# A change to a kernel

A Trainium2 kernel in raw Bass. Each change is traced through the code before it is run; then its result is given, and at the end why.

## The inputs

From the reference program:

~~~python
kernel_name = 'mk_xattn_seq_d1_seqx_r2_1ab7d9'
_drawn_inputs = setup_inputs
def setup_inputs(seed: int=0):
    np.random.seed(seed)
    _w = jnp.asarray
    def _rec_inputs():
        import jax
        import jax.numpy as jnp
        _rk = jax.random.key(seed)
        x = -0.000125 + 0.9999 * jax.random.normal(jax.random.fold_in(_rk, 1), (4, 1024, 1024), jnp.float32)
        _lenS = 1024 - jax.random.randint(jax.random.fold_in(_rk, 7), (4,), 0, max(1, 1024 // 4) + 1, jnp.int32)
        _lenS2 = 2048 - jax.random.randint(jax.random.fold_in(_rk, 8), (4,), 0, max(1, 2048 // 4) + 1, jnp.int32)
        _ctx_1024P = jax.random.normal(jax.random.fold_in(_rk, 11), (4, 16, 512), jnp.float32)
        _ctx_1024c = jax.random.dirichlet(jax.random.fold_in(_rk, 511), 0.3 * jnp.ones((16,), jnp.float32), (4, 2048))
        _ctx_1024t = jnp.einsum('bsk,bkd->bsd', _ctx_1024c, _ctx_1024P)
        _ctx_1024t = _ctx_1024t * jax.lax.rsqrt(jnp.mean(jnp.square(_ctx_1024t)) + 1e-12) * 0.953939
        ctx_1024 = 4.13588e-05 + 0.999923 * (_ctx_1024t + 0.3 * jax.random.normal(jax.random.fold_in(_rk, 611), (4, 2048, 512), jnp.float32))
        return (x, ctx_1024)
    x, ctx_1024 = _rec_inputs()
    def _L0_xattn_setup():
        import jax, jax.numpy as jnp
        import numpy as np
        EPS = 1e-06
        def _rmsnorm(x, w):
            var = jnp.mean(jnp.square(x), axis=-1, keepdims=True)
            return x * jax.lax.rsqrt(var + EPS) * w
        key = jax.random.key(seed)
        ks = jax.random.split(key, 6)
        B, N, M = (4, 2048, 1024)
        d_model, memory_dim = (1024, 512)
        hidden_states = jax.random.normal(ks[0], (B, N, d_model), dtype=jnp.float32)
        memory = jax.random.normal(ks[1], (B, M, memory_dim), dtype=jnp.float32)
        W_mem = jax.random.normal(ks[2], (d_model, memory_dim), dtype=jnp.float32) / np.sqrt(memory_dim)
        W_gate = jax.random.normal(ks[3], (d_model, 2 * d_model), dtype=jnp.float32) / np.sqrt(2 * d_model)
        b_gate = jax.random.normal(ks[4], (d_model,), dtype=jnp.float32) * 0.01
        norm_w = jnp.ones((d_model,), dtype=jnp.float32)
        return {'hidden_states': hidden_states, 'memory': memory, 'W_mem': W_mem, 'W_gate': W_gate, 'b_gate': b_gate, 'norm_w': norm_w}
    _L0_xattn_all = _L0_xattn_setup()
    _L0_xattn_in = {k: v for k, v in _L0_xattn_all.items() if k in ('W_mem', 'W_gate', 'b_gate', 'norm_w')}
    del _L0_xattn_all
    return {'x': x, 'ctx_1024': ctx_1024, 'L0_xattn_W_mem': _L0_xattn_in['W_mem'], 'L0_xattn_W_gate': _L0_xattn_in['W_gate'], 'L0_xattn_b_gate': _L0_xattn_in['b_gate'], 'L0_xattn_norm_w': _L0_xattn_in['norm_w']}
def setup_inputs(seed=0):
    import zlib
    import numpy as np
    out = dict(_drawn_inputs(seed))
    spreads = {'L0_xattn_norm_w': (1.0, 0.2)}
    factors = {'L0_xattn_b_gate': 50.71}
    for name, (base, spread) in spreads.items():
        noise = np.random.default_rng([zlib.crc32(name.encode()), seed]).standard_normal(out[name].shape)
        drawn = base * np.exp(spread * noise) if base else spread * noise
        out[name] = jnp.asarray(drawn.astype(out[name].dtype))
    for name, factor in factors.items():
        out[name] = (out[name] * factor).astype(out[name].dtype)
    return out
~~~

## The kernel

This version passes the check below. Parts that the changes do not touch are left out, as marked.

~~~python
from contextlib import ExitStack
import concourse.bass as bass
from concourse import mybir
ALU = mybir.AluOpType
ACT = mybir.ActivationFunctionType
AX_X = mybir.AxisListType.X
F32 = mybir.dt.float32
F32R = mybir.dt.float32r
P = 128
NQ = 4
SQ = 32
BANK = 512
# ... lines 13 to 15 left out
def build(nc, x, mem, w_mem, w_gate, b_gate, norm_w, out):
    NB, N, D = x.shape
    _, M, C = mem.shape
# ... lines 19 to 22 left out
    UPB = N // P
# ... lines 24 to 41 left out
    with ExitStack() as ctx:
# ... lines 43 to 101 left out
        GPB, LPB, PPB, HM = UPB, 6, UPB // 2, M // 2
# ... lines 103 to 156 left out
        def gemm(b, h, k):
            return GPB * b + PPB * h + k
        def gemm_of(b, h, pair):
            return [gemm(b, h, k) for k in range(PPB) if pair_of(b, h, k) == pair][0]
# ... lines 161 to 164 left out
        def left_set(L):
            b, l = divmod(L, LPB)
            return (l + 1) % 2 if b == 0 or l >= PPB else l % 2
        def left_pair(L):
            b, l = divmod(L, LPB)
            return l if l < PPB else pair_of(b, 1, l - 2)
# ... lines 171 to 189 left out
        def am_unit(b, i):
            return UPB * b + 2 * (PPB - 1 - i // 2) + i % 2
# ... lines 192 to 300 left out
        def _(sp):
# ... lines 302 to 447 left out
            def load_px(b, i):
# ... lines 449 to 451 left out
                elif i == 1:
# ... lines 453 to 458 left out
                for h in range(2):
                    G = gemm_of(b, h, PPB - 1 - i // 2)
# ... lines 461 to 612 left out
        def _(pool):
# ... lines 614 to 616 left out
            def w_sums(H, *ids):
                b11, b21, b12, b22, t1, t2, t3, t4 = w_blocks(H)
                for n in ids:
# ... lines 620 to 625 left out
                    elif n == 2:
                        pool.wait_ge(mt_sum, 4 * H + 1)
                        a, b, dst = b22, t1, t2
                    elif n == 3:
# ... lines 630 to 646 left out
            def q_lo(L, *ids):
                for n in ids:
# ... lines 649 to 714 left out
        def _(act):
# ... lines 716 to 806 left out
            def w_hi_of(H, *ids):
                for n in ids:
                    if n in (2, 3, 5, 7):
                        act.wait_ge(mt_sum, 4 * H + {2: 1, 3: 2, 5: 3, 7: 4}[n])
                    elif H == HG:
                        act.wait_ge(wc_loaded, 16 * 4)
                    else:
                        act.wait_ge(mt_t, 4 * w_turn(H) + {1: 1, 4: 2, 6: 4}[n])
                    if H == 0:
                        act.wait_ge(z_prod, LAST_PAIR + (1, 1, 2, 2, 4, 6, 6)[n - 1])
                    elif H == 1:
                        act.wait_ge(z_prod, LAST_PAIR + NPROD)
                    elif H % 2 == 0:
                        act.wait_ge(s_prod[n], GPB * (H // 2))
                    else:
                        act.wait_ge(av_done, (UPB * (H // 2) - 1) * MB + (n - 1) // 2 + 1)
                    nc.scalar.copy(c_w[w_region(H)][n - 1][:, HI].rearrange("p t n -> p (t n)"), w_product(H, n)
                                   ).then_inc(mt_hi, 1)
            def q_hi(L, *ids):
                b, l = divmod(L, LPB)
                for n in ids:
                    if n == 1:
                        act.wait_ge(uq_loaded[L % 2], 16 * (L // 2 + 1))
                    elif n == 2:
                        act.wait_ge(uq_sum, 4 * (L + 1))
                    last_use = s_prod[(4, 5, 7)[n - 1]]
                    if b == 0 and l < 2:
                        act.wait_ge(z_prod, LAST_PAIR + ((2, 4, 4), (5, 5, 5))[l][n - 1])
                    elif l == 0:
                        if n < 3:
                            act.wait_ge(last_use, GPB * b)
                        else:
                            act.wait_ge(av_done, UPB * b * MB)
                    elif l == 1:
                        act.wait_ge(av_done, UPB * b * MB - (3, 1, 0)[n - 1])
                    elif l == 2 and n == 2 and b > 0:
                        act.wait_ge(av_done, UPB * b * MB)
                    else:
                        act.wait_ge(last_use, GPB * b + (0, 0, 1, 2, 5, 6)[l])
                    nc.scalar.copy(left_group(L, n)[:, HI], q_group(L, n)).then_inc(uq_hi, 1)
            def mn_hi_of(b, g):
                act.wait_ge(mn_loaded[g], (b + 1) * (16 * NQ))
                for n in (2 * g + 1, 2 * g + 2):
                    if n <= NPROD:
                        act.wait_ge(s_prod[n], gemm(b, 0, PPB - 1) + 1)
                nc.scalar.copy(b_mn(b)[:, g, HI].rearrange("p s c -> p (s c)"), b_in[g]).then_inc(mn_hi, 1)
            def seed_b(b, h, k):
                act.wait_ge(s_prod[1], gemm(b, h, k) + 1)
                _, _, s_cb, _ = s_bank[k % 2]
                if b == 0 and h == 0 and k == 0:
                    act.wait_ge(z_ev, (NPAIR - 1) * NEV + EV_C21)
                if b > 0 and h == 0 and k == 0:
                    act.wait_ge(pt_ready, UPB * b * MB)
                nc.scalar.copy(s_cb, s_bank[k % 2][0]).then_inc(copy_b, 1)
            def keep_22(b, h, k):
                G = gemm(b, h, k)
                act.wait_ge(s_prod[2], G + 1)
                if G >= 2:
                    act.wait_ge(p_stored[k % 2][1], 16 * (G // 2))
                if G == 0:
                    act.wait_ge(uq_ready, 3)
                if b > 0 and h == 0 and k == 0:
                    act.wait_ge(pt_t, UPB * b * MB)
                if b > 0 and h == 0 and k == 1:
                    act.wait_ge(mt_t, 4 * (2 * b + 2))
                nc.scalar.copy(quad(s_out[k % 2], 1, 1), s_bank[k % 2][3]).then_inc(copy_22, 1)
            def keep_12(b, h, k):
                G = gemm(b, h, k)
                act.wait_ge(s_prod[3], G + 1)
                if G >= 2:
                    act.wait_ge(p_stored[k % 2][0], 16 * (G // 2))
                nc.scalar.copy(quad(s_out[k % 2], 0, 1), s_bank[k % 2][0]).then_inc(copy_12, 1)
            def exps(b, h, k, u):
                act.wait_ge(neg_ready[u], gemm(b, h, k) + 1)
                unit = 2 * pair_of(b, h, k) + u
                nc.scalar.activation(unit_tile(s_out[k % 2], u), bank_pair[2 * (k % 2) + 1 - u][:], ACT.Exp,
                                     bias=neg_max[:, UPB * h + unit:UPB * h + unit + 1], scale=SCALE,
                                     accum_out=half_sum[:, UPB * h + unit:UPB * h + unit + 1]).then_inc(exp_done[u], 1)
            def scores_act(b, h, k, fill):
                seed_b(b, h, k)
                keep_22(b, h, k)
                fill(0)
                keep_12(b, h, k)
                if k:
                    exps(b, h, k - 1, 1)
                elif h:
# ... lines 893 to 899 stand in the diff
                if i > 0:
                    act.wait_ge(av_done, (A - 1) * MB + g + 1)
                elif g < MB - 1:
                    act.wait_ge(s_prod[5], GPB * (b + 1) - 1)
                else:
                    act.wait_ge(s_prod[7], GPB * (b + 1))
                nc.scalar.copy(b_pt(HI, g), ps_t[g % 2]).then_inc(pt_hi, 1)
            def weight_exp(b, i):
                Q = PPB * b + i // 2
                act.wait_ge(wt_diff, Q + 1)
                lo = 2 * (PPB - 1 - i // 2)
                nc.scalar.activation(weight[:, lo:lo + 2], weight[:, lo:lo + 2], ACT.Exp, scale=SCALE
                                     ).then_inc(wt_exp, 1)
            def first_half(b, i):
                A = UPB * b + i
                act.wait_ge(av_done, A * MB + 2)
                act.wait_ge(wt_step, NWT * (PPB * b + i // 2 + 1))
                if A > 0:
                    act.wait_ge(am_stored, 64 * A)
                col = 3 * UPB + am_unit(0, i)
# ... lines 920 to 930 stand in the diff
                    pt_hi_of(b, i + 1, 1)
                late()
                if following:
# ... lines 934 to 955 stand in the diff
            def fill_second(b, k):
# ... lines 957 to 980 stand in the diff
                        w_hi_of(H + 2, 5, 6, 7)
                return early
            def fill_late(b, i):
                def late():
                    if i == UPB - 2 and b < NB - 1:
                        q_hi(LPB * (b + 1), 1, 2)
                return late
            for b in range(NB):
                for k in range(PPB):
                    scores_act(b, 0, k, fill_first(b, k))
                for k in range(PPB):
                    scores_act(b, 1, k, fill_second(b, k))
                for i in range(UPB - 1):
                    products_act(b, i, fill_early(b, i), fill_late(b, i))
                if b < NB - 1:
                    products_act(b, UPB - 1, following=False)
            pt_hi_of(NB - 1, UPB - 1, 3)
            w_hi_of(HC, 1, 2)
            act.wait_ge(ca_t, 2)
            split_at(0, 1, 0)
            act.wait_ge(ca_sum, 4)
            split_at(0, 2, 0)
            first_half(NB - 1, UPB - 1)
            w_hi_of(HC, 3, 4, 5, 6, 7)
            def seed_z(p):
                act.wait_ge(gz_prod, p * NPROD + 1)
                nc.scalar.copy(zb[:], za[:]).then_inc(gz_seed, 1)
            def gate(p, par, u, h, ev):
                act.wait_ge(gz_ev, p * NGEV + ev)
                v = quad(c_gate[par], u, h)
                nc.scalar.activation(v, v, ACT.Sigmoid).then_inc(gate_done, 1)
            def copy_c(p, product, dst, ps):
                act.wait_ge(gc_prod, p * NPROD + product)
                nc.scalar.copy(dst, ps[:]).then_inc(gc_copy, 1)
            def square(p, par, u, wait=True):
                act.wait_ge(fused_done, p * 2 + (u + 1))
                if u or wait:
                    act.wait_ge(sq_done, p * 2 + u)
                nc.scalar.activation(c_square, unit_tile(c_u[par], u), ACT.Square, scale=float(D) ** -0.5,
                                     accum_out=sq_mean[:, u:u + 1]
                                     ).then_inc(sq_done, 1)
            def pair_act(p, par, i=None, following=True):
                seed_z(p)
                square(p - 1, 1 - par, 0, wait=i is not None)
                square(p - 1, 1 - par, 1)
                copy_c(p, 1, cb[:], ca)
                if following:
                    act.wait_ge(gc_prod, p * NPROD)
                    act.wait_ge(ca_t, p * 2 + 4)
                    split_at(1 - par, 1, 1)
                gate(p, par, 0, 0, Z11)
                if i is not None:
                    act.wait_ge(out_stored[par][1], i * 16)
                copy_c(p, 2, quad(c_u[par], 1, 1), cf)
                if following:
                    act.wait_ge(ca_sum, p * 4 + 8)
                    split_at(1 - par, 2, 1)
                gate(p, par, 1, 1, Z22)
                if i is not None:
                    act.wait_ge(out_stored[par][0], i * 16)
                copy_c(p, 3, quad(c_u[par], 0, 1), ca)
                if following:
                    split_at(1 - par, 3, 1)
                gate(p, par, 0, 1, Z12)
                gate(p, par, 1, 0, Z21)
            act.wait_ge(av_done, NUNIT * MB)
            split_at(0, 3, 0)
            seed_z(0)
            gate(0, 0, 0, 0, Z11)
            copy_c(0, 1, cb[:], ca)
            gate(0, 0, 1, 1, Z22)
            act.wait_ge(mt_ready, NPROD * (HC + 1))
            copy_c(0, 2, quad(c_u[0], 1, 1), cf)
            copy_c(0, 3, quad(c_u[0], 0, 1), ca)
            act.wait_ge(ca_t, 4)
            split_at(1, 1, 1)
            gate(0, 0, 0, 1, Z12)
            act.wait_ge(ca_sum, 8)
            split_at(1, 2, 1)
            split_at(1, 3, 1)
# ... lines 1061 to 1073 left out
        def _(dve):
# ... lines 1075 to 1186 left out
            def z_split_first(*ids):
                for i in ids:
# ... lines 1189 to 1283 left out
            def w_transpose(H, j, halves=(0, 1)):
                t = w_turn(H)
                dve.wait_ge(mt_loaded[j], (t + 1) * (16 * NQ))
                src = raw_of(H, j).rearrange("p (b t j) -> p t b j", t=CT, j=SQ)
                for kh in halves:
                    if H == 0:
                        dve.wait_ge(z_ready, NPROD * (NPAIR - 1) + ((2, NPROD - 1), (NPROD, NPROD))[j][kh])
                    else:
                        dve.wait_ge(mt_ready, NPROD * H)
                    if H == 1 and j == 0 and kh == 1:
                        dve.wait_ge(uq_ready, 3)
                    if H == 1 and j == 1:
                        dve.wait_ge(mt_t, 4 * t + 2)
                    if H % 2 == 0 and H > 0:
                        dve.wait_ge(mn_ready, MB * (H // 2))
                    nc.vector.transpose(w_blocks(H)[2 * j + kh].rearrange("p (t b i) -> p t b i", t=CH, i=SQ),
                                        src[:, CH * kh:CH * (kh + 1)]).then_inc(mt_t, 1)
            def w_lo(H, *ids):
                for n in ids:
                    dve.wait_ge(mt_hi, NPROD * H + n)
                    w = c_w[w_region(H)][n - 1]
                    minus_hi(w[:, LO].rearrange("p t n -> p (t n)"), w_product(H, n),
                             w[:, HI].rearrange("p t n -> p (t n)")).then_inc(mt_ready, 1)
            def mn_lo(b, g):
                dve.wait_ge(mn_hi, b * MB + g + 1)
                minus_hi(b_mn(b)[:, g, LO].rearrange("p s c -> p (s c)"), b_in[g],
                         b_mn(b)[:, g, HI].rearrange("p s c -> p (s c)")).then_inc(mn_ready, 1)
            def unit_max(b, h, k, u):
                G, unit = gemm(b, h, k), 2 * pair_of(b, h, k) + u
                col = UPB * h + unit
                nc.vector.reduce_max(half_max[:, col:col + 1], bank_pair[2 * (k % 2) + 1 - u][:], AX_X
                                     ).then_inc(max_done[u], 1)
                dve.wait_ge(max_done[u], G + 1)
                m = half_max[:, col:col + 1]
                if h:
                    nc.vector.tensor_tensor(run_max[:, unit:unit + 1], m, half_max[:, unit:unit + 1], ALU.max
                                            ).then_inc(run_done[u], 1)
                    dve.wait_ge(run_done[u], PPB * b + k + 1)
                    m = run_max[:, unit:unit + 1]
                nc.vector.tensor_scalar(neg_max[:, col:col + 1], m, -SCALE, None, ALU.mult).then_inc(neg_ready[u], 1)
            def close_0(b, h, k):
                G = gemm(b, h, k)
                dve.wait_ge(s_prod[6], G + 1)
                dve.wait_ge(copy_12, G + 1)
                s_cf = s_bank[k % 2][3]
                nc.vector.tensor_tensor(s_cf, s_cf, quad(s_out[k % 2], 0, 1), ALU.add).then_inc(add_12, 1)
                dve.wait_ge(add_12, G + 1)
                dve.wait_ge(s_prod[4], G + 1)
                unit_max(b, h, k, 0)
            def add_last(b, h, k):
                G = gemm(b, h, k)
                dve.wait_ge(s_prod[5], G + 1)
                dve.wait_ge(copy_22, G + 1)
                s_ca, s_cx, _, _ = s_bank[k % 2]
                nc.vector.tensor_tensor(s_cx, s_ca, quad(s_out[k % 2], 1, 1), ALU.add).then_inc(add_22, 1)
            def close_1(b, h, k):
                G = gemm(b, h, k)
                dve.wait_ge(s_prod[7], G + 1)
                dve.wait_ge(add_22, G + 1)
                unit_max(b, h, k, 1)
            def scores_dve(b, h, k, fill):
                before = (b, h, k - 1) if k else (b, 0, PPB - 1) if h else None
                if before is not None:
                    add_last(*before)
                fill(0)
                if before is not None:
                    close_1(*before)
                fill(1)
                close_0(b, h, k)
                fill(2)
            def pt_transpose(b, i, g):
                A = UPB * b + i
                if g % 2 == 0:
                    dve.wait_ge(px_loaded[i % 2][g // 2], (A // 2 + 1) * (16 * NQ))
                if i == 0 and g < 2:
                    dve.wait_ge(exp_done[0], GPB * (b + 1) - 1)
                else:
                    dve.wait_ge(pt_ready, A * MB + g - 1)
                v = b_px(i)[:, HM * (g // 2):HM * (g // 2 + 1)].rearrange("p (b k j) -> p k b j", b=TPB, j=SQ)
                nc.vector.transpose(ps_t[g % 2].rearrange("p (k b i) -> p k b i", k=TPB, i=SQ),
                                    v[:, TPB * (g % 2):TPB * (g % 2 + 1)]).then_inc(pt_t, 1)
            def pt_lo_of(b, i, g):
                dve.wait_ge(pt_hi, (UPB * b + i) * MB + g + 1)
                minus_hi(b_pt(LO, g), ps_t[g % 2], b_pt(HI, g)).then_inc(pt_ready, 1)
            def weights_of_halves(b, i):
                Q, lo = PPB * b + i // 2, 2 * (PPB - 1 - i // 2)
                w, total, inverse, scaled = (weight[:, UPB * n + lo:UPB * n + lo + 2] for n in range(4))
                nc.vector.tensor_tensor(w, half_max[:, lo:lo + 2], run_max[:, lo:lo + 2], ALU.subtract
                                        ).then_inc(wt_diff, 1)
                dve.wait_ge(wt_exp, Q + 1)
                for u in range(2):
                    dve.wait_ge(exp_done[u], gemm_of(b, 1, PPB - 1 - i // 2) + 1)
                nc.vector.tensor_tensor(total, w, half_sum[:, lo:lo + 2], ALU.mult).then_inc(wt_step, 1)
                dve.wait_ge(wt_step, NWT * Q + 1)
                nc.vector.tensor_tensor(total, total, half_sum[:, UPB + lo:UPB + lo + 2], ALU.add).then_inc(wt_step, 1)
                dve.wait_ge(wt_step, NWT * Q + 2)
                nc.vector.reciprocal(inverse, total).then_inc(wt_step, 1)
                dve.wait_ge(wt_step, NWT * Q + 3)
                nc.vector.tensor_tensor(scaled, w, inverse, ALU.mult).then_inc(wt_step, 1)
            def join_halves(b, i):
                A, col = UPB * b + i, 2 * UPB + am_unit(0, i)
                dve.wait_ge(av_done, A * MB + MB)
                dve.wait_ge(first_part, A + 1)
# ... lines 1387 to 1405 stand in the diff
            def block_op(dst, a, b, op, signal):
                nc.vector.tensor_tensor(dst, a, b, op).then_inc(signal, 1)
            def transpose_am(p, src, tile=1):
                dve.wait_ge(ain_loaded, (p + 1) * 32)
                for u in range(2):
                    transpose_blocks(atf(tile)[:, C * u:C * (u + 1)], src[u], CT).then_inc(ca_t, 1)
            def sums_of_am(p, tile=1):
                a11, a12, a21, a22, s1, s3, s2, s4 = atf_block(tile)
                dve.wait_ge(ca_t, p * 2 + 2)
                block_op(s1, a21, a22, ALU.add, ca_sum)
                block_op(s3, a11, a21, ALU.subtract, ca_sum)
                dve.wait_ge(ca_sum, p * 4 + 1)
                block_op(s2, s1, a11, ALU.subtract, ca_sum)
                dve.wait_ge(ca_sum, p * 4 + 3)
                block_op(s4, a12, s2, ALU.subtract, ca_sum)
            def split_at(p, n, par, tile=1):
                dve.wait_ge(ca_hi, p * NGROUP + n)
                group = (at_12, at_s, at_22)[n - 1][par]
                minus_hi(group[:, LO], atf_group(tile, n), group[:, HI]).then_inc(ca_ready, 1)
            c_ain_units = [c_ain[:, C * u:C * (u + 1)] for u in range(2)]
            def gate_part(p, par, product, ps, u, h, opened=0):
                dve.wait_ge(gz_prod, p * NPROD + product)
                if opened:
                    dve.wait_ge(gz_ev, p * NGEV + opened)
                v = quad(c_gate[par], u, h)
                nc.vector.tensor_tensor(v, ps[:], v, ALU.add).then_inc(gz_ev, 1)
            def context_part(p, par, product, copied, ps, u, h):
                dve.wait_ge(gc_prod, p * NPROD + product)
                dve.wait_ge(gc_copy, p * 3 + copied)
                v = quad(c_u[par], u, h)
                nc.vector.tensor_tensor(v, ps[:], v, ALU.add).then_inc(gc_ev, 1)
            def gated(p, par, u, h, src, product=0, opened=0):
                if product:
                    dve.wait_ge(gc_prod, p * NPROD + product)
                if opened:
                    dve.wait_ge(gc_ev, p * NGEV + opened)
                dve.wait_ge(gate_done, p * 4 + GATE[u, h])
                nc.vector.tensor_tensor(quad(c_u[par], u, h), src, quad(c_gate[par], u, h), ALU.mult
                                        ).then_inc(gc_ev, 1)
            def scale(p, par, u):
                dve.wait_ge(rstd_done, p * 2 + (u + 1))
                v = unit_tile(c_u[par], u)
                nc.vector.scalar_tensor_tensor(out=v, in0=v, scalar=rstd[:, u:u + 1], in1=c_nw, op0=ALU.mult,
                                               op1=ALU.mult).then_inc(out_ready, 1)
            def residual_unit(p, par, u):
                dve.wait_ge(xres_loaded, p * 16 + 16)
                dve.wait_ge(gc_ev, p * NGEV + (U12, U21)[u])
                v = unit_tile(c_u[par], u)
                nc.vector.tensor_tensor(v, v, unit_tile(c_xres, u), ALU.add).then_inc(fused_done, 1)
            def pair_c(p, par, i=None, following=True):
                gated(p - 1, 1 - par, 1, 0, ca[:], product=7)
                residual_unit(p - 1, 1 - par, 1)
                dve.wait_ge(zx_loaded[par], (1 if i is None else i + 1) * 16)
                gate_part(p, par, 2, zf, 1, 1)
                gate_part(p, par, 3, za, 0, 1)
                if following:
                    transpose_am(p + 1, c_ain_units)
                gate_part(p, par, 4, zb, 0, 0)
                if following:
                    sums_of_am(p + 1)
                gate_part(p, par, 5, za, 1, 1, Z22_OPEN)
                if following:
                    split_at(p + 1, 1, 1 - par)
                scale(p - 1, 1 - par, 0)
                gate_part(p, par, 6, zf, 0, 1, Z12_OPEN)
                if following:
                    split_at(p + 1, 2, 1 - par)
                else:
                    scale(p - 1, 1 - par, 1)
                if i is not None:
                    dve.wait_ge(out_stored[par][0], i * 16)
                gated(p, par, 0, 0, cb[:], product=4)
                if not following:
                    residual(0, 0, U11)
                gate_part(p, par, 7, za, 1, 0)
                if following:
                    split_at(p + 1, 3, 1 - par)
                    scale(p - 1, 1 - par, 1)
                context_part(p, par, 5, COPY_22, ca, 1, 1)
                if following:
                    context_part(p, par, 6, COPY_12, cf, 0, 1)
                gated(p, par, 1, 1, quad(c_u[par], 1, 1), opened=U22_OPEN)
                if not following:
                    residual(1, 1, U22 - 1)
                    context_part(p, par, 6, COPY_12, cf, 0, 1)
                gated(p, par, 0, 1, quad(c_u[par], 0, 1), opened=U12_OPEN if following else U12_OPEN + 1)
                if following:
                    residual_unit(p, par, 0)
            LP = NPAIR - 1
            def residual(u, h, count):
                v = quad(c_u[1], u, h)
                dve.wait_ge(xres_loaded, NPAIR * 16)
                dve.wait_ge(gc_ev, LP * NGEV + count)
                nc.vector.tensor_tensor(v, v, quad(c_xres, u, h), ALU.add).then_inc(fused_done, 1)
            def block_first(i):
                if i == 2:
                    w_transpose(0, 0, (0,))
                if i == 6:
                    w_transpose(0, 0, (1,))
            def memory_first(i):
                if i == 0:
                    w_transpose(0, 1)
                if i == 1:
                    w_lo(0, 1)
                if i == 2:
                    w_lo(0, 2)
                if i == 3:
                    w_lo(0, 3, 4)
            pair_dve(NPAIR - 2, after=False, between=block_first)
            pair_dve(NPAIR - 1, following=False, after=False, between=memory_first)
            def fill_first(b, k):
                H = 2 * b
# ... lines 1518 to 1526 stand in the diff
                            w_lo(1, 2)
                        if k == 3 and n == 1:
                            w_lo(1, 3, 4)
                    elif k > 0 and n < 2:
                        w_lo(H + 1, 2 * k - 1 + n)
                return fill
            def fill_second(b, k):
                H = 2 * b
                def fill(n):
                    if k == 0 and n == 0:
# ... lines 1537 to 1543 stand in the diff
                        pt_transpose(b, 0, 1)
                    if k == 3 and n == 1:
# ... lines 1546 to 1561 stand in the diff
                        w_lo(H + 2, 7)
                    if i == 6:
                        w_transpose(H + 3, 1)
                return early
            def fill_late(b, i):
                H = 2 * b
                def late():
                    if i in (2, 3, 4):
                        w_lo(H + 2, 2 * i - 3, 2 * i - 2)
                    if i == 5:
                        w_transpose(H + 3, 0)
                return late
            for b in range(NB):
                for k in range(PPB):
                    scores_dve(b, 0, k, fill_first(b, k))
                for k in range(PPB):
                    scores_dve(b, 1, k, fill_second(b, k))
                add_last(b, 1, PPB - 1)
                for i in range(UPB - 1):
                    products_dve(b, i, fill_early(b, i), fill_late(b, i))
                if b < NB - 1:
                    products_dve(b, UPB - 1, following=False)
                    join_halves(b, UPB - 1)
            LU = NB - 1, UPB - 1
            pt_lo_of(*LU, 3)
            join_halves(NB - 1, UPB - 2)
            transpose_am(0, c_ain0, 0)
            sums_of_am(0, 0)
            w_lo(HC, 1, 2)
            split_at(0, 1, 0, 0)
            split_at(0, 2, 0, 0)
            w_lo(HC, 3, 4)
            join_halves(*LU)
            w_lo(HC, 5, 6)
            dve.wait_ge(zx_loaded[0], 16)
            gate_part(0, 0, 2, zf, 1, 1)
            split_at(0, 3, 0, 0)
            gate_part(0, 0, 3, za, 0, 1)
            w_lo(HC, 7)
            gate_part(0, 0, 4, zb, 0, 0)
            gate_part(0, 0, 5, za, 1, 1, Z22_OPEN)
            gate_part(0, 0, 6, zf, 0, 1, Z12_OPEN)
            gate_part(0, 0, 7, za, 1, 0)
            dve.wait_ge(mt_ready, NPROD * (HC + 1))
            transpose_am(1, c_ain_units)
            gated(0, 0, 0, 0, cb[:], product=4)
            sums_of_am(1)
            split_at(1, 1, 1)
            context_part(0, 0, 5, COPY_22, ca, 1, 1)
            split_at(1, 2, 1)
            split_at(1, 3, 1)
            context_part(0, 0, 6, COPY_12, cf, 0, 1)
            gated(0, 0, 1, 1, quad(c_u[0], 1, 1), opened=U22_OPEN)
            gated(0, 0, 0, 1, quad(c_u[0], 0, 1), opened=U12_OPEN)
            residual_unit(0, 0, 0)
            dve.wait_ge(nw_loaded, 16)
            pair_c(1, 1)
            with dve.Fori(1, NPAIR // 2 - 1) as i:
                for par in range(2):
                    pair_c(i * 2 + par, par, i)
            pair_c(LP - 1, 0, NPAIR // 2 - 1)
            pair_c(LP, 1, NPAIR // 2 - 1, following=False)
            residual(0, 1, U12)
            gated(LP, 1, 1, 0, ca[:], product=7)
            residual(1, 0, U21)
            v = quad(c_u[1], 1, 0)
            dve.wait_ge(fused_done, 2 * LP + 4)
            dve.wait_ge(sq_done, LP * 2 + 3)
            nc.vector.tensor_tensor_reduce(out=quad(c_gate[0], 1, 0), in0=v, in1=v, scale=1.0 / D, scalar=0.0,
                                           op0=ALU.mult, op1=ALU.add, accum_out=sum_part[:, 2:3]).then_inc(sq_done, 1)
            scale(LP, 1, 0)
            dve.wait_ge(rstd_done, NUNIT)
            for h in (1, 0):
                v = quad(c_u[1], 1, h)
                nc.vector.scalar_tensor_tensor(out=v, in0=v, scalar=rstd[:, 1:2], in1=c_nw[:, BANK * h:BANK * (h + 1)],
                                               op0=ALU.mult, op1=ALU.mult).then_inc(out_ready, 1)
        @block.tensor
        def _(pe):
            def product(dst, lhs, rhs, first, last):
                for n, (a, b) in enumerate(PASSES):
# ... lines 1642 to 1728 left out
            def score_product(b, h, k, n):
# ... lines 1730 to 1735 left out
                if n == 1:
                    if b == 0 and h == 0 and k == 0:
                        pe.wait_ge(z_ev, (NPAIR - 1) * NEV + EV_S3)
                    elif h == 0 and k < 2:
# ... lines 1740 to 1743 left out
                if n == 2:
                    if b == 0 and h == 0 and k == 0:
                        pe.wait_ge(z_ev, NPAIR * NEV)
                    elif h == 0 and k < 2:
# ... lines 1748 to 1762 left out
            def scores(b, h, k):
# ... lines 1764 to 1767 left out
                elif h:
                    score_product(b, 0, PPB - 1, 7)
# ... lines 1770 to 1785 left out
            for b in range(NB):
                for h in range(2):
                    for k in range(PPB):
                        scores(b, h, k)
                for i in range(UPB):
                    for g in range(MB):
                        with_memory(b, i, g)
                        if i == 0 and g == 0:
                            score_product(b, 1, PPB - 1, 7)
# ... lines 1795 to 1819 left out
            def context_product(p, par, n, first=False):
# ... lines 1821 to 1824 left out
                elif n == 1:
# ... lines 1826 to 1870 left out
~~~

## The check

Each version is built for the chip and then run in the instruction-level simulator with its race detector on. The run must end, and the outputs must be finite and agree with the reference within bounds. A version can fail by a data race, a semaphore race, a deadlock, NaN or inf, wrong values, a read of memory that it has not written, or a refusal by the build. The simulator fills memory that was never written with NaN and refuses most reads of bytes that still belong to an earlier tile.

## Change 1, to the kernel above

~~~diff
--- before.py
+++ after.py
@@ -893,7 +893,6 @@
                     exps(b, 0, PPB - 1, 1)
                 fill(1)
                 exps(b, h, k, 0)
-                fill(2)
             def pt_hi_of(b, i, g):
                 A = UPB * b + i
                 act.wait_ge(pt_t, A * MB + g + 1)
@@ -920,11 +919,17 @@
                 nc.scalar.activation(am_out[:], am_bank[i % 2][0], ACT.Copy, scale=weight[:, col:col + 1]
                                      ).then_inc(first_part, 1)
             def products_act(b, i, early=lambda: None, late=lambda: None, following=True):
+                if i == 0:
+                    pt_hi_of(b, 0, 2)
                 pt_hi_of(b, i, 3)
+                if i == 0:
+                    pt_hi_of(b, 1, 0)
                 if i % 2 == 0:
                     weight_exp(b, i)
+                if i == 0:
+                    exps(b, 1, PPB - 1, 1)
                 early()
-                if following:
+                if following and i > 0:
                     pt_hi_of(b, i + 1, 0)
                 first_half(b, i)
                 if following:
@@ -934,22 +939,24 @@
                     pt_hi_of(b, i + 1, 2)
             w_hi_of(0, 1, 2, 3, 4)
             q_hi(0, 1, 2, 3)
-            w_hi_of(0, 5, 6, 7)
+            w_hi_of(0, 5, 6)
             def fill_first(b, k):
                 H, L = 2 * b, LPB * b
                 def fill(n):
                     if b == 0:
+                        if k == 0 and n == 1:
+                            w_hi_of(0, 7)
                         if k < 3:
-                            q_hi(L + k + 1, *((1, 2), (3,), ())[n])
-                        ids = ((), (), (1,)), ((), (), ()), ((), (), (2,)), ((3,), (4, 5), (6, 7))
-                        ids = {0: ((), (), ()), 1: ((), (), (1,)), 2: ((), (), (2,)), 3: ((3,), (4, 5), (6, 7))}[k]
-                        w_hi_of(H + 1, *ids[n])
+                            q_hi(L + k + 1, *((1, 2), (3,))[n])
+                        if k > 0:
+                            w_hi_of(H + 1, *(((), (1,)), ((), (2,)), ((3,), (4, 5)))[k - 1][n])
                         return
                     if k == 0 and n == 0:
                         q_hi(L, 3)
                     if k < 3:
-                        q_hi(L + k + 1, *((1, 2), (3,), ())[n])
-                        w_hi_of(H + 1, *((), (2 * k + 1,), (2 * k + 2,))[n])
+                        q_hi(L + k + 1, *((1, 2), (3,))[n])
+                        if n == 1:
+                            w_hi_of(H + 1, 2 * k + 1, 2 * k + 2)
                     elif n == 0:
                         w_hi_of(H + 1, 7)
                 return fill
@@ -957,24 +964,21 @@
                 L = LPB * b
                 def fill(n):
                     if k in (1, 2):
-                        q_hi(L + 3 + k, *((1, 2), (3,), ())[n])
-                        if n == 2:
+                        q_hi(L + 3 + k, *((1, 2), (3,))[n])
+                        if n == 1:
                             mn_hi_of(b, k + 1)
-                    elif k == 0 and n != 1:
-                        mn_hi_of(b, n // 2)
-                    elif k == 3 and n == 0:
-                        pt_hi_of(b, 0, 0)
-                        pt_hi_of(b, 0, 1)
-                    elif k == 3 and n == 2:
-                        pt_hi_of(b, 0, 2)
+                    elif k == 0:
+                        if b == 0 and n == 0:
+                            w_hi_of(1, 6, 7)
+                        mn_hi_of(b, n)
+                    else:
+                        pt_hi_of(b, 0, n)
                 return fill
             def split_at(par, n, p):
                 nc.scalar.copy((at_12, at_s, at_22)[n - 1][par][:, HI], atf_group(p, n)).then_inc(ca_hi, 1)
             def fill_early(b, i):
                 H = 2 * b
                 def early():
-                    if i == 0:
-                        exps(b, 1, PPB - 1, 1)
                     if i in (2, 3):
                         w_hi_of(H + 2, 2 * i - 3, 2 * i - 2)
                     if i == 4:
@@ -1387,19 +1391,29 @@
                 nc.vector.scalar_tensor_tensor(out=am_out[:], in0=am_bank[i % 2][1], scalar=weight[:, col:col + 1],
                                                in1=am_out[:], op0=ALU.mult, op1=ALU.add).then_inc(am_ready, 1)
             def products_dve(b, i, early=lambda: None, late=lambda: None, following=True):
+                if i == 0:
+                    pt_transpose(b, 0, 3)
+                    pt_lo_of(b, 0, 2)
+                    mn_lo(b, 3)
+                    pt_transpose(b, 1, 0)
+                    close_1(b, 1, PPB - 1)
                 pt_lo_of(b, i, 3)
                 if i > 0:
                     join_halves(b, i - 1)
                 if i % 2 == 0:
                     weights_of_halves(b, i)
-                early()
+                if i > 0:
+                    early()
                 if following:
-                    pt_transpose(b, i + 1, 0)
+                    if i > 0:
+                        pt_transpose(b, i + 1, 0)
                     pt_transpose(b, i + 1, 1)
                     pt_lo_of(b, i + 1, 0)
                     pt_transpose(b, i + 1, 2)
                     pt_lo_of(b, i + 1, 1)
                     pt_transpose(b, i + 1, 3)
+                if i == 0:
+                    early()
                 late()
                 if following:
                     pt_lo_of(b, i + 1, 2)
@@ -1518,9 +1532,11 @@
                 def fill(n):
                     if b == 0:
                         if k == 0 and n == 0:
-                            w_lo(0, 5, 6, 7)
+                            w_lo(0, 5, 6)
                         if k < 2 and n == 1:
                             w_transpose(1, k)
+                        if k == 0 and n == 2:
+                            w_lo(0, 7)
                         if k == 2 and n == 0:
                             w_lo(1, 1)
                         if k == 3 and n == 0:
@@ -1537,7 +1553,7 @@
                         w_lo(H + 1, *((5, 6, 7) if b == 0 else (7,)))
                     if k == 0 and n == 1:
                         mn_lo(b, 0)
-                    if k in (1, 2) and n == 0:
+                    if k in (1, 2) and n == 1:
                         mn_lo(b, k)
                     if k == 3 and n == 0:
                         pt_transpose(b, 0, 0)
@@ -1546,16 +1562,10 @@
                         pt_lo_of(b, 0, 0)
                         pt_transpose(b, 0, 2)
                         pt_lo_of(b, 0, 1)
-                    if k == 3 and n == 2:
-                        pt_transpose(b, 0, 3)
-                        pt_lo_of(b, 0, 2)
                 return fill
             def fill_early(b, i):
                 H = 2 * b
                 def early():
-                    if i == 0:
-                        mn_lo(b, 3)
-                        close_1(b, 1, PPB - 1)
                     if b < NB - 1 and i < 2:
                         w_transpose(H + 2, i)
                     if i == 5:
~~~

### Trace

**Step 1. The hunks in order.**
- `scores_act`: drops `fill(2)` on the Scalar queue.
- `products_act`: at i == 0, adds `pt_hi_of(b,0,2)` and `pt_hi_of(b,1,0)`. It also takes `exps(b,1,PPB-1,1)` in from `fill_early`. Touches `ps_t`, `b_pt(HI)`, `pt_hi`, `exp_done[1]`.
- Scalar prologue: `w_hi_of(0,5,6,7)` becomes `(0,5,6)`. Touches `mt_hi`.
- Scalar `fill_first`: product 7 of H = 0 goes to k = 0, n = 1, and the H = 1 splits are redistributed.
- Scalar `fill_second`: gains `w_hi_of(1,6,7)`. Its `mn_hi_of` and `pt_hi_of` calls sit in slots 0 and 1.
- `products_dve`: at i == 0, two transposes, `pt_lo_of(b,0,2)`, `mn_lo(b,3)` and `close_1` come first, and `early()` comes late.
- Vector `fill_first`: k = 0, n = 0 becomes `w_lo(0,5,6)`, and `w_lo(0,7)` moves to k = 0, n = 2. Touches `mt_ready`.
- Vector `fill_second` and `fill_early`: `mn_lo(b,k)` goes to n = 1, and the k = 3, n = 2 and i = 0 work is removed.

**Step 2. Constants.** N = 1024 gives `UPB` = 8, `PPB` = 4, `GPB` = 8. M = 2048 and the use of g = 0..3 give `MB` = 4. `NPROD` has its definition left out. `w_hi_of` and `w_lo` run n = 1..7 per H, and `w_lo` waits `mt_hi >= NPROD * H + n`. The gate code also uses products up to 7 with `p * NPROD + product`. `NPROD` is therefore 7.

**Step 3. `mt_hi` on Scalar, b = 0.** The prologue makes n = 1..4, then 5 and 6, so `mt_hi` = 6. `scores_act(0,0,0,...)` runs `seed_b`, `keep_22`, `fill(0)`, `keep_12`, `fill(1)`, and `fill(1)` makes the seventh.
- After that, k = 1 gives product 1 of H = 1, k = 2 gives 2, k = 3 gives 3 and then 4, 5. `fill_second(0,0)` slot 0 gives 6 and 7.
- The total for H = 1 is seven in ascending order, so the numbering agrees with `NPROD * H + n`.

Can Scalar reach `fill(1)`? It needs `s_prod[1..3]` of gemm 0, which are products before the seventh. The PE's waits are mostly left out.

**Step 4. `mt_ready` on Vector, b = 0, first gemm.** `memory_first` runs `w_lo(0,1)`, `w_lo(0,2)`, `w_lo(0,3,4)`, giving 4 increments. `scores_dve(0,0,0,...)` has `before` = None, so its order is `fill(0)`, `fill(1)`, `close_0`, `fill(2)`.
- `fill(0)`: `w_lo(0, 5, 6)` brings `mt_ready` to 6.
- `fill(1)`: `if k < 2 and n == 1: w_transpose(1, k)` calls `w_transpose(1, 0)`.
- `fill(2)`: `w_lo(0, 7)` would bring `mt_ready` to 7.

What does `w_transpose(1, 0)` wait for? With H = 1, the branch `if H == 0` is not taken, and `else: dve.wait_ge(mt_ready, NPROD * H)` waits for 7. The wait stands inside the loop over `kh`, before the first transpose. Before the change, slot 0 made 5, 6 and 7, so the wait was met on arrival.

**Step 5. Can anything else supply the seventh increment?** The printed signaller of `mt_ready` is `w_lo`'s `minus_hi(...).then_inc(mt_ready, 1)`, on the Vector queue. The counts agree with it being the only one: seven per H, tested as `NPROD * H` and, at the end, as `NPROD * (HC + 1)`. The Pool sums feed `mt_sum`, the Scalar copies feed `mt_hi`, and the Vector transposes feed `mt_t`. Scalar making `mt_hi` = 7 does not help, because the Vector instruction that would use it stands behind the blocked wait.

ScalarE and VectorE queues are strict FIFO, as the Trainium skill's page on TensorE states. The wait itself is issued in program order on the Vector sequencer, so `w_lo(0, 7)` cannot pass it. Vector stops with `mt_ready` at 6.

**Step 6. Who stops with it.** `close_0(0,0,0)` never runs, so `neg_ready[0]` stays at 0. Scalar halts in `exps(0,0,0,0)` on `act.wait_ge(neg_ready[u], 1)`. PE cannot get product 7 of H = 0 either. No branch avoids the state, since b = 0, k = 0 is the first trip.

**Step 7. The transpose's purpose.** Does the wait guard anything real? It keeps raw blocks shared between turns from being overwritten before `minus_hi` has read `w_product(0, 7)`. The wait is thus a genuine guard, and the cycle comes from moving only `w_lo(0, 7)` behind it.

**Step 8. Products stage, i = 0.** Scalar order for b = 0: `pt_hi_of(0,0,0)`, `(0,0,1)`, `(0,0,2)`, `(0,0,3)`, `(0,1,0)`. Vector's `pt_lo_of(b,0,2)` waits `pt_hi >= 3` and `pt_lo_of(b,0,3)` waits 4.
- `pt_transpose(0,1,0)` waits `pt_ready >= 3`, given by `pt_lo_of(0,0,2)` just before, so `ps_t[0]` has been read.
- `pt_hi_of(b,1,0)` waits `av_done >= 1`, covering the reuse of `b_pt(HI,0)`.
- The wait of `pt_transpose(0,1,0)` on `px_loaded[1]` depends on `load_px`, whose deciding lines are left out.

**Step 9. The weight exchange.** Scalar's `weight_exp` waits `wt_diff`, which Vector raises after `close_1` and `pt_lo_of(b,0,3)`. Vector then waits `wt_exp`, and `exp_done[1]` for pair 3. Scalar issues `weight_exp` before `exps(b,1,3,1)`, and those `exps` need only the `neg_ready[1]` of the earlier `close_1`. No cycle appears among these calls.

**Step 10. Memory splits.** `mn_hi_of` runs g = 0 and 1 at k = 0, 2 at k = 1, 3 at k = 2. `mn_lo` runs 0 at k = 0, 1 and 2 at k = 1 and 2, and 3 in the products stage. Both are ascending, which matches `b * MB + g + 1`.

**Step 11. Weighing.** The product-stage reordering holds on the printed lines. The Vector queue, in its very first score gemm, waits for an `mt_ready` value that only its own later `w_lo(0, 7)` can produce. That happens on every schedule and before any reordered products code. The forecast is a deadlock: Vector held at `mt_ready >= 7` with the semaphore at 6, and Scalar and the rest behind it.

Verdict before the run: it deadlocks (chance of passing: 2 in 100).

### Result

The version deadlocked.

~~~text
DeadlockException: Deadlock detected!
simulate(): machine quiescent with 22 timeline(s) still parked — deadlock:
  core 0 I-1459: parked on SemWait { wait: SyncWait { sync_type: semaphore, id: 165, ant_name: Some("uq_hi"), wait_mode: sem_ge_imm, wait_value: Some(7), wait_reg: None }, receive_overhead_ns: 35 }
  core 0 I-2188: parked on SemWait { wait: SyncWait { sync_type: semaphore, id: 183, ant_name: Some("neg_ready0"), wait_mode: sem_ge_imm, wait_value: Some(1), wait_reg: None }, receive_overhead_ns: 8 }
[cut]
~~~

## Trying a fix

Step 4 found it. In the cut message, `neg_ready0` 1 is Scalar's `exps(0, 0, 0, 0)`; `uq_hi` 7, likely Pool's `q_lo`, needs Scalar's next copy. Scalar is therefore past `w_hi_of(0, 7)`, so `w_lo(0, 7)` can run just before `w_transpose(1, 0)`.

~~~diff
--- before.py
+++ after.py
@@ -1534,8 +1534,8 @@
                         if k == 0 and n == 0:
                             w_lo(0, 5, 6)
+                        if k == 0 and n == 1:
+                            w_lo(0, 7)
                         if k < 2 and n == 1:
                             w_transpose(1, k)
-                        if k == 0 and n == 2:
-                            w_lo(0, 7)
                         if k == 2 and n == 0:
                             w_lo(1, 1)
~~~

Vector raises `mt_ready` to 7 before `w_transpose(1, 0)` tests it, and the order 5, 6, 7 stays. The new wait for `mt_hi` 7 comes before `close_0`, but Scalar's copy comes before its `exps`, so no cycle forms there. The main risk is a second fault in the reordered products stage, where the deciding lines of `load_px` and the Pool queue are not printed. Chance of passing: 83 in 100.

The patched version passed the check.

The patched version passes, so the cycle is cured with the wait kept and only `w_lo(0, 7)` moved; it was not run on a chip. It gives up the slot 2 place of `w_lo(0, 7)`: `close_0` again follows it. "Scalar's next copy" is true only of `uq_hi`: `seed_b` copies first. Naming Pool's `q_lo` guessed at left-out lines. No run tested the other hunks alone.

## Why change 1 failed

The deciding rule comes from the code: a queue cannot wait for a count that only its own later instruction supplies. Before the change, `w_lo(0, 5, 6, 7)` in slot 0 met the wait inside `w_transpose(1, 0)`. The message lines shown do not print Vector's wait on `mt_ready`; the code gives it, and the patch, which moves only `w_lo(0, 7)`, bears it out. A chip would hang too (not run), since the Trainium skill's page on debugging hangs lists unsatisfiable semaphore waits as a cause.

The trace in hindsight. The forecast was right, and steps 4 to 6 decided it.

Step 7 is false where it says the wait guards "raw blocks": `raw_of(H, j)` is the source of the transpose, and what is written is `w_blocks(H)`. That these blocks are shared between turns rests on left-out lines.

Step 4's "met on arrival" is too strong, and so is the try's "before `w_transpose(1, 0)` tests it": the increment fires when the last instruction of `w_lo(0, 7)` completes, so the wait may hold until then, but it is met.

Step 8 left `load_px` open, also on left-out lines. The patched version keeps the reordered calls of steps 8 to 10, so its pass settles that doubt for the simulator.

To carry over. When one of an engine's increments is moved to a later slot, check every wait on that semaphore which the same engine issues between the old place and the new one, including waits inside helpers such as `w_transpose`. Check also the waits there whose count another engine gives only after that increment.
